# A change to a kernel

A Trainium2 kernel in raw Bass for eight cores. Each change is traced through the code before it is run; then its result is given, and at the end why.

## The inputs

From the reference program:

~~~python
kernel_name = 'mk_perceiver_d1_seqx_r4_063c63'
~~~

The reference program's inputs, by name, type and shape, before any split over the cores:

~~~text
x: float32 [4, 256, 256]
ctx_1024: float32 [4, 4096, 256]
mask_BxS2_bf0: bool [4, 4096]
L0_xattn_Wq: float32 [256, 256]
L0_xattn_bq: float32 [256]
L0_xattn_Wkv: float32 [256, 512]
L0_xattn_bkv: float32 [512]
L0_xattn_Wout: float32 [256, 256]
L0_xattn_bout: float32 [256]
L0_attn_Wq: float32 [256, 256]
L0_attn_Wk: float32 [256, 256]
L0_attn_Wv: float32 [256, 256]
L0_attn_Wo: float32 [256, 256]
L0_attn_W_gamma: float32 [16]
L0_attn_b_gamma: float32 [16]
L0_attn_W_lambda: float32 [16]
L0_attn_b_lambda: float32 [16]
L0_ffn_gate_w: float32 [8, 256]
L0_ffn_wg: float32 [8, 128, 256]
L0_ffn_wu: float32 [8, 128, 256]
L0_ffn_wd: float32 [8, 256, 128]
L0_ffn_sg: float32 [128, 256]
L0_ffn_su: float32 [128, 256]
L0_ffn_sd: float32 [256, 128]
~~~

## The kernel

This version passes the check below. Parts that the changes do not touch are left out, as marked.

~~~python
from contextlib import ExitStack
import numpy as np
import concourse.bass as bass
import concourse.mybir as mybir
F32 = mybir.dt.float32
F32R = mybir.dt.float32r
BF16 = mybir.dt.bfloat16
U8 = mybir.dt.uint8
ALU = mybir.AluOpType
ACT = mybir.ActivationFunctionType
AX = mybir.AxisListType
CORES = 8
P = 128
B, T, D = 4, 256, 256
S = 4096
H, HD = 16, 16
NC = D // P
NQ = T // P
OWN = 1
CH = 512
NCH = S // CH
KT = S // P
HP = P // HD
PAIRS = H // 2
HALF = S // 2
STEPS_PAIR = 16
STEPS = PAIRS * STEPS_PAIR
BLOCKS = 2 * NQ * NCH
ROW = 64
AUX = 3
USED = AUX + 3 * HD
K_PARTS = (0, 0, 1)
SLOTS = 6
PROBS = 4
RAW = 2
PARTS = 4
LAG = 2
LOWS = 4
SCALE = HD ** -0.5
LN_EPS = 1e-5
NORM_EPS2 = 1e-24
E, F = 8, 128
GROUPS = E // 2
HPB = 4
SPLIT_PASSES = [(w, t, c) for c in range(NC) for w, t in ((0, 0), (0, 1), (1, 0))]
FIRST_PIECES = [(0, 0, 2), (1, 0, 2), (0, 2, 4), (1, 2, 4), (0, 4, 6), (1, 4, 6), (0, 6, 7), (0, 7, 8), (1, 6, 8)]
CB = 2 * NQ
PRE_MORE = 2
WOVEN = 4 * (NCH - 3) + 4
M_STEPS = STEPS - STEPS_PAIR - 4
def make_units():
    units, steps = [], []
    def add(what, b0, blocks, step):
        units.append((what, b0, blocks))
        steps.append(step)
    first = [(p, b) for p, c0, c1 in FIRST_PIECES for b in range(CB * c0, CB * c1)]
    early = CB * sum(c1 - c0 for _, c0, c1 in FIRST_PIECES[:-1]) + 2 * PRE_MORE
    for pair, b in first[0:early:2]:
        add(pair, b, 2, None)
    left = first[early:]
    left += [(p, b) for p in range(2, PAIRS) for b in range(BLOCKS)]
    turned, at, total = 0, 0, len(left)
    while at < total or turned < PAIRS:
        step = at * M_STEPS // total if at < total else max(M_STEPS, STEPS_PAIR * (turned + 1) + 3)
        wide = len(units) % 2 == 0
        if turned < PAIRS and step >= STEPS_PAIR * (turned + 1) + 3 and (not wide or at == total):
            add("turn", turned, 0, step)
            turned += 1
            continue
        pair, b = left[at]
        n = 2 if wide and at + 1 < total and left[at + 1][0] == pair else 1
        add(pair, b, n, step)
        at += n
    return units, steps
UNITS, UNIT_STEP = make_units()
LAST_UNIT = {p: max(n for n, u in enumerate(UNITS) if u[0] == p) for p in range(PAIRS)}
TURN_UNIT = {u[1]: n for n, u in enumerate(UNITS) if u[0] == "turn"}
PIECE_START = {(p, CB * c0) for p, c0, _ in FIRST_PIECES}
STEP_UNITS = {s: [n for n, at in enumerate(UNIT_STEP) if at == s] for s in range(STEPS + 4)}
PRE_UNITS = UNIT_STEP.count(None)
WARM = {"first": 26, "rows": 2, "between": 2, "lead": 10, "last": 2, "turn": 2, "on": 11, "ln2": 19, "copy": 3, "qv": 8, "ln3": 14}
def build(nc, x, ctxT_in, mask, carry_in, Wq, Wk, Wv, Wout, cols_in, rows_all, AqT, AkT, AvT, AoT, gateT, guT, downT, out):
    with ExitStack() as top:
        sems = {}
        def sem(name):
            if name not in sems:
                sems[name] = top.enter_context(nc.semaphore(name))
            return sems[name]
        def sb(name, shape, dt=F32, scope=top):
            return scope.enter_context(nc.sbuf_tensor(name, shape, dt))
        ps = top.enter_context(nc.psum_tensor("ps", [P, 8, 512], F32))
        x_sb = sb("x_sb", [P, NQ, D])
        ident = sb("ident", [P, P])
        identb = sb("identb", [P, P], BF16)
        stats = sb("stats", [P, NQ, 6])
        mv = sb("mv", [P, NQ, 2])
        veps = sb("veps", [P, NQ])
        rstd = sb("rstd", [P, NQ])
        newt = sb("newt", [P, NQ])
        mhalf = sb("mhalf", [P, NQ])
        head_row = sb("head_row", [P, HP])
        block_mask = sb("block_mask", [P, HP, HD])
        spread = sb("spread", [H, H, HD])
        scratch = ExitStack()
        q_high = [sb(f"q_high{i}", [P, T], F32R, scope=scratch) for i in range(2)]
        scratch.close()
        starts = sb("starts", [P, HPB, P])
        carry = sb("carry", [H, 1])
        bc = sb("bc", [P, 2 * D + 4 * H])
        bv_bc, bout_bc = bc[:, 0:D], bc[:, D:2 * D]
        gl_bc = bc[:, 2 * D:2 * D + 4 * H].rearrange("p (i h) -> p i h", i=4)
        scrap = sb("scrap", [P, 1])
        scratch = ExitStack()
        sxn = sb("sxn", [P, NQ, D], scope=scratch)
        scratch.close()
        wout_sb = sb("wout_sb", [P, NC, D])
        scratch = ExitStack()
        q_cut = [sb(f"q_cut{i}", [P, T], scope=scratch) for i in range(2)]
        scratch.close()
        o_un = sb("o_un", [P, H, NQ, HD + 1])
        region = ExitStack()
        ctx_high = [sb(f"ctx_high{i}", [P, NC, CH], F32R, scope=region) for i in range(PARTS)]
        ctx_low = [sb(f"ctx_low{i}", [P, NC, CH], F32R, scope=region) for i in range(PARTS)]
        region.close()
        late = ExitStack()
        third = [sb(f"kslot{4 + i}", [P, HALF], F32R, scope=late) for i in range(2)]
        aqT = sb("aqT", [P, NC, D], scope=late)
        akT = sb("akT", [P, NC, D], scope=late)
        avT = sb("avT", [P, NC, D], scope=late)
        aoT = sb("aoT", [P, NC, D], scope=late)
        one_head = sb("one_head", [H, H, P], scope=late)
        late.close()
        sb("region", [P, 2 * PARTS * NC * CH])
        keys = ExitStack()
        kp0 = sb("kp0", [P, 2, S], F32R, scope=keys)
# ... lines 136 to 150 left out
        late_p = [sb(f"pT{i}", [P, 4, T], scope=loop) for i in range(2, PROBS)]
        cols = sb("cols", [P, NC + PAIRS + 1], scope=loop)
        bk_col, bq_col, low_col = cols[:, 0:NC], cols[:, NC:NC + PAIRS], cols[:, NC + PAIRS:NC + PAIRS + 1]
        mask_u8 = sb("mask_u8", [KT, P], U8, scope=loop)
        mrow = sb("mrow", [KT, P], scope=loop)
# ... lines 156 to 164 left out
        scratch = ExitStack()
        wqx = sb("wqx", [P, NC, PAIRS * P], scope=scratch)
        scratch.close()
        kslot3 = sb("kslot3", [P, HALF], F32R, scope=loop)
        kslot = [kslot0, kslot1, kslot2, kslot3, *third]
        qall = sb("qall", [P, PAIRS, T], F32R, scope=loop)
        accS = sb("accS", [P, T], scope=loop)
        pm = sb("pm", [P, PAIRS * BLOCKS], scope=loop)
        nm = sb("nm", [P, 2, 2 * NQ], scope=loop)
        mt = sb("mt", [P, 2, NQ, P], scope=loop)
# ... lines 175 to 222 left out
        NCK = 2 * NCH
        FILL = 16 * 2 * len(K_PARTS)
        LATE = (7 + HPB) * 16
        def key_bank(c):
            return 4 if c == 1 else 2
        def unit_bank(n):
            return 6 if n % 2 else 4
        def half_slot(pair, half):
            return (2 * pair + half) % SLOTS
        def low_done(c):
            return (sem("ctx_low_first"), c + 1) if c < LOWS else (sem("ctx_low_rest"), c - LOWS + 1)
        @block.sync
        def _(sp):
            def load_chunk(c):
                if c >= RAW:
                    sp.wait_ge(*low_done(c - RAW))
                sp.dma_start(ctx_raw[c % RAW][:, :, :], ctxT_in[c]).then_inc(sem(f"ctx_loaded{c % RAW}"), 16)
            def key_rows(pair, dst, dst_lo, lo, hi, done):
                g, p0 = divmod(2 * pair, HP)
                for a in range(2):
                    for r, part in enumerate(K_PARTS):
                        row = ROW * a + AUX + HD * r
                        sp.dma_start(dst[row:row + HD, dst_lo:dst_lo + hi - lo].bitcast(F32),
                                     kp[g][p0 + a:P:HP, part, lo:hi].bitcast(F32)).then_inc(done, 16)
            def piece(pair, c0, c1):
                sp.wait_ge(sem("k_low"), NC * c1)
                key_rows(pair, kslot[half_slot(pair, c0 // 4)], c0 * CH % HALF, c0 * CH, c1 * CH, sem(f"piece{pair}_{c0}"))
            def fill(pair, half):
                i = half_slot(pair, half)
                key_rows(pair, kslot[i], 0, half * HALF, (half + 1) * HALF, sem(f"slot_filled{i}"))
            def mask_rows(half):
                sp.wait_ge(sem("slot_ones"), 2 * half + 2)
                for a in range(2):
                    sp.dma_start(kslot[half][ROW * a:ROW * a + 1, :].bitcast(F32).rearrange("o (c k) -> o c k", k=P),
                                 mrow[half * KT // 2:(half + 1) * KT // 2, :]).then_inc(sem(f"aux_rows{half}"), 16)
            def copy_aux(half, i):
                sp.wait_ge(sem(f"aux_rows{half}"), 32)
                for a in range(2):
                    sp.dma_start(kslot[i][ROW * a:ROW * a + AUX, :].bitcast(F32),
                                 kslot[half][ROW * a:ROW * a + AUX, :].bitcast(F32)).then_inc(sem(f"aux_rows{i}"), 16)
# ... lines 263 to 282 left out
            piece(1, 2, 4)
            sp.wait_ge(sem("q_done"), PAIRS)
            mask_rows(1)
            copy_aux(1, 3)
# ... lines 287 to 296 left out
            for dst, src in ((aqT, AqT), (akT, AkT), (avT, AvT), (aoT, AoT)):
                sp.dma_start(dst[:, :, :], src.rearrange("(c p) n -> p c n", p=P)).then_inc(sem("late_loaded"), 16)
            for pair in range(3, PAIRS):
                for half in range(2):
                    sp.wait_ge(sem("s2_done"), STEPS_PAIR * (pair - 3) + STEPS_PAIR // 2 * (half + 1))
                    fill(pair, half)
                if pair == 4:
# ... lines 304 to 320 left out
        def _(pool):
# ... lines 322 to 330 left out
            def slot_ones(half):
                for a in range(2):
                    pool.memset(kslot[half][ROW * a:ROW * a + AUX, :].bitcast(F32), 1.0).then_inc(sem("slot_ones"), 1)
                    pool.wait_ge(sem("slot_ones"), 2 * half + a + 1)
            pool.wait_ge(sem("mt_ones"), 1)
            slot_ones(0)
            def inverse_root(name, n):
                pool.wait_ge(sem(name + "_var"), 1)
                pool.tensor_tensor(rstd[:, 0:n], veps[:, 0:n], mhalf[:, 0:n], ALU.pow).then_inc(sem(name + "_root"), 1)
            def split_low(c):
                pool.wait_ge(sem("ctx_highs"), c + 1)
                if c >= PARTS:
                    pool.wait_ge(sem("v_proj"), 2 * (c - PARTS + 1))
                pool.tensor_tensor(ctx_low[c % PARTS][:, :, :], ctx_raw[c % RAW][:, :, :], ctx_high[c % PARTS][:, :, :].bitcast(F32),
                                   ALU.subtract).then_inc(sem("ctx_low_rest"), 1)
            def query_cut(pair):
                pool.wait_ge(sem("q_high"), pair + 1)
                if pair >= 2:
                    pool.wait_ge(sem("q_done"), pair - 1)
                pool.tensor_scalar(q_cut[pair % 2][:, :], q_high[pair % 2][:, :].bitcast(F32), low_col, 1.0, ALU.mult,
                                   ALU.mult).then_inc(sem("q_cut"), 1)
            pool.wait_ge(sem("wq_loaded"), 16)
            pool.wait_ge(sem("wqx_zero"), 1)
            for r in range(len(K_PARTS)):
                pool.tensor_copy(wqx[:, :, :].rearrange("p c (h e) -> p c h e", e=ROW)[:, :, :, AUX + HD * r:AUX + HD * (r + 1)],
                                 wq_sb[:, :, :].rearrange("p c (h e) -> p c h e", e=HD)).then_inc(sem("wqx_ready"), 1)
# ... lines 357 to 360 left out
            pool.wait_ge(sem("cols_loaded"), 16)
            for pair in range(PAIRS):
                query_cut(pair)
            split_low(4)
            split_low(5)
            pool.wait_ge(sem("q_done"), PAIRS)
            slot_ones(1)
            split_low(6)
# ... lines 369 to 403 left out
            def last_constants():
# ... lines 405 to 415 left out
                pool.memset(ao_pad[:, :, :], 0.0).then_inc(sem("ao_padded"), 1)
            for pair in range(PAIRS):
                split_max(pair)
                if pair == 1:
# ... lines 420 to 426 left out
        def _(pe):
            def transpose(dst, src, idt, **k):
                return pe.matmul(dst, src, idt, start=True, stop=True, is_transpose=True, **k)
            def turn_tiles(name, bank, src):
                for c in range(NC):
                    for t in range(NQ):
                        m = transpose(ps[:, bank, (c * NQ + t) * P:(c * NQ + t + 1) * P], src[:, t, c * P:(c + 1) * P], ident[:, :])
                m.then_inc(sem(name + "_turned"), 1)
            def keep_warm(n, bank):
                for _ in range(n):
                    pe.matmul(ps[:, bank, :], identb[:, :], identb[:, :].unsqueeze(1).broadcast_to([P, 4, P]), start=True, stop=True)
            def project_keys(c, g):
                if g == 0:
                    pe.wait_ge(*low_done(c))
                if c >= 2:
                    pe.wait_ge(sem("k_low"), (1 if c == 2 else 2 * c - 1) + g)
                for n, (wi, ti, dc) in enumerate(SPLIT_PASSES):
                    part = (ctx_high, ctx_low)[ti][c % PARTS]
                    m = pe.matmul(ps[:, key_bank(c) + g, :], wk[wi][:, dc, g * P:(g + 1) * P], part[:, dc, :],
                                  start=n == 0, stop=n == len(SPLIT_PASSES) - 1)
                m.then_inc(sem("k_proj"), 1)
            def project_values(c, half):
                if c == 0:
                    pe.wait_ge(sem("wv_low"), 1)
                else:
                    pe.wait_ge(sem("v_evacuated"), 2 * c - 1 + half)
                for j in range(2):
                    t = 2 * half + j
                    for n, (wi, ti, dc) in enumerate(SPLIT_PASSES):
                        part = (ctx_high, ctx_low)[ti][c % PARTS]
                        m = pe.matmul(ps[:, half, j * D:(j + 1) * D], part[:, dc, t * P:(t + 1) * P], wv[wi][:, dc, :],
                                      start=n == 0, stop=n == len(SPLIT_PASSES) - 1)
                m.then_inc(sem("v_proj"), 1)
            def project_queries(pair):
                if pair >= 2:
                    pe.wait_ge(sem("q_done"), pair - 1)
                for c in range(NC):
                    m = pe.matmul(ps[:, 6 + pair % 2, 0:T], wqx[:, c, pair * P:(pair + 1) * P], sxnT[:, c, :],
                                  start=c == 0, stop=c == NC - 1)
                m.then_inc(sem("q_proj"), 1)
            def max_block(pair, b, bank):
                kc, qt, a = b // 4, b // 2 % 2, b % 2
                rows = slice(ROW * a, ROW * a + USED)
                return pe.matmul(ps[:, bank, :], qall[rows, pair, qt * P:(qt + 1) * P],
                                 kslot[half_slot(pair, kc // 4)][rows, kc % 4 * CH:(kc % 4 + 1) * CH], start=True, stop=True)
            def unit(n):
                what, b0, blocks = UNITS[n]
                bank = unit_bank(n)
                if n >= 2:
                    pe.wait_ge(sem("unit_read"), n - 1)
                else:
                    pe.wait_ge(sem("q_done"), PAIRS)
                if what == "turn":
                    turn_acc(b0, bank)
                    return
                for b in range(b0, b0 + blocks):
                    if (what, b) in PIECE_START:
                        pe.wait_ge(sem(f"piece{what}_{b // CB}"), FILL)
                        pe.wait_ge(sem(f"aux_rows{half_slot(what, b // 16)}"), 32)
                    elif what >= 2 and b % 16 == 0:
                        i = half_slot(what, b // 16)
                        pe.wait_ge(sem(f"slot_filled{i}"), FILL * ((what - 2) // 3 + 1))
                        pe.wait_ge(sem(f"aux_rows{i}"), 32)
                    m = max_block(what, b, bank + b - b0)
                m.then_inc(sem("unit_filled"), 1)
            def turn_acc(pair, bank):
                pe.wait_ge(sem("acc_copied"), pair + 1)
                for qt in range(NQ):
                    m = transpose(ps[:, bank, qt * P:(qt + 1) * P], accS[:, qt * P:(qt + 1) * P], ident[:, :])
                m.then_inc(sem("unit_filled"), 1)
            def turn_max(pair):
                pe.wait_ge(sem("mt_parts"), 2 * pair + 2)
                if pair:
                    pe.wait_ge(sem("exp_done"), STEPS_PAIR * pair - 1)
                else:
                    pe.wait_ge(sem("v_evacuated"), NCK)
                for qt in range(NQ):
                    m = transpose(ps[:, 0, qt * P:(qt + 1) * P], mt[:, pair % 2, qt, :], ident[:, :])
                m.then_inc(sem("mt_turned"), 1)
            def scores(s):
                pair, u = divmod(s, STEPS_PAIR)
                if u == 0:
                    pe.wait_ge(sem("qrow_ready"), 2 * pair + 2)
                if s == 0:
                    pe.wait_ge(sem("v_evacuated"), NCK)
                    pe.wait_ge(sem("k_low"), NCK)
                if s >= 2:
                    pe.wait_ge(sem("exp_done"), s - 1)
                for j in range(2):
                    kt = 2 * u + j
                    for a in range(2):
                        rows = slice(ROW * a, ROW * a + USED)
                        m = pe.matmul(ps[:, 2 * (s % 2) + a, j * T:(j + 1) * T],
                                      kslot[half_slot(pair, kt // 16)][rows, kt % 16 * P:(kt % 16 + 1) * P], qall[rows, pair, :],
                                      start=True, stop=True)
                m.then_inc(sem("s2_done"), 1)
            def weigh(s):
                pair, u = divmod(s, STEPS_PAIR)
                pe.wait_ge(sem("exp_done"), s + 1)
                if s == 0:
                    pe.wait_ge(sem("acc_zero"), 1)
                    pe.wait_ge(sem("v_ones"), 1)
                if u == 0 and pair:
                    pe.wait_ge(sem("acc_copied"), pair)
                for i in range(4):
                    m = pe.matmul(ps[32 * i:32 * i + HD + 1, 7, 0:T], vall[:, 2 * pair + i // 2, 2 * u + i % 2, :],
                                  pT[s % PROBS][:, i, :], start=u == 0, stop=u == STEPS_PAIR - 1, tile_position=(0, 32 * i))
                m.then_inc(sem("pv_done"), 1)
            pe.wait_ge(sem("ident_ready"), 1)
            keep_warm(WARM["first"], 0)
            pe.wait_ge(sem("wk_low"), 1)
            for c in range(2):
                for g in range(NC):
                    project_keys(c, g)
            pe.wait_ge(sem("ident_ready"), 2)
            pe.wait_ge(sem("ln1_normed"), NQ)
            turn_tiles("ln1", 7, sxn)
            pe.wait_ge(sem("wqx_ready"), len(K_PARTS))
            pe.wait_ge(sem("ln1T_ready"), 1)
            project_queries(0)
            project_queries(1)
            project_keys(2, 0)
            project_queries(2)
            project_queries(3)
            project_values(0, 0)
            project_queries(4)
            project_queries(5)
            project_values(0, 1)
            project_queries(6)
            project_queries(7)
            project_keys(2, 1)
            for c in range(3, NCH):
                for i in range(2):
                    project_keys(c, i)
                    project_values(c - LAG, i)
                    unit(4 * (c - 3) + 2 * i)
                    unit(4 * (c - 3) + 2 * i + 1)
            for c in range(NCH - LAG, NCH):
                for i in range(2):
                    project_values(c, i)
                    unit(WOVEN - 4 + 2 * (c - NCH + LAG) + i)
            pe.wait_ge(sem("k_low"), NCK)
            for n in range(WOVEN, PRE_UNITS):
                keep_warm(WARM["between"], 2)
                unit(n)
            keep_warm(WARM["lead"], 2)
            turn_max(0)
            for s in range(0, STEPS + 4, 2):
                boundary = s % STEPS_PAIR == 0 and 0 < s < STEPS
                if boundary:
                    for n in STEP_UNITS[s]:
                        unit(n)
                if s < STEPS:
                    scores(s)
                if not boundary:
                    for n in STEP_UNITS[s]:
                        unit(n)
                if s < STEPS:
                    scores(s + 1)
                for n in STEP_UNITS[s + 1]:
                    unit(n)
                if M_STEPS <= s < STEPS:
                    pe.wait_ge(sem("unit_read"), LAST_UNIT[PAIRS - 1] + 1)
                    for _ in range(WARM["last"]):
                        max_block(PAIRS - 1, 1, 5)
                if 2 <= s <= STEPS:
                    weigh(s - 2)
                    weigh(s - 1)
                if s % STEPS_PAIR == STEPS_PAIR - 2 and s < STEPS - 2:
                    turn_max(s // STEPS_PAIR + 1)
                    keep_warm(WARM["turn"], 1)
            keep_warm(WARM["on"], 3)
            pe.wait_ge(sem("on_ready"), 1)
            turn_tiles("on", 0, on)
            keep_warm(WARM["copy"], 3)
            pe.wait_ge(sem("onT_ready"), 1)
            pe.wait_ge(sem("wout_loaded"), 16)
            for t in range(NQ):
                for c in range(NC):
                    m = pe.matmul(ps[:, 1, t * D:(t + 1) * D], onT[:, c, t * P:(t + 1) * P], wout_sb[:, c, :],
                                  start=c == 0, stop=c == NC - 1)
            m.then_inc(sem("x_proj"), 1)
            keep_warm(WARM["ln2"], 3)
            pe.wait_ge(sem("late_loaded"), LATE)
            pe.wait_ge(sem("ln2_normed"), NQ)
            turn_tiles("ln2", 2, xn2)
            keep_warm(WARM["copy"], 3)
            pe.wait_ge(sem("ln2T_ready"), 1)
            for t in range(NQ):
                for c in range(NC):
                    m = pe.matmul(ps[:, 3, t * D:(t + 1) * D], xn2T[:, c, t * P:(t + 1) * P], akT[:, c, :],
                                  start=c == 0, stop=c == NC - 1)
            m.then_inc(sem("rk_proj"), 1)
            for i, w in enumerate((aqT, avT)):
                for g in range(NC):
                    for c in range(NC):
                        m = pe.matmul(ps[:, 5, (2 * i + g) * P:(2 * i + g + 1) * P], w[:, c, g * P:(g + 1) * P],
                                      xn2T[:, c, OWN * P:T], start=c == 0, stop=c == NC - 1)
            m.then_inc(sem("qv_proj"), 1)
            for c in range(NC):
                m = pe.matmul(ps[:, 4, 0:D], xn2T[:, c, 0:P], avT[:, c, :], start=c == 0, stop=c == NC - 1)
            m.then_inc(sem("vf_proj"), 1)
            def affinity(hg):
                pe.wait_ge(sem("q_placed"), HPB * (hg + 1))
                pe.matmul(ps[:, (0, 1, 6, 7)[hg], :], vT[:, hg // 2, :], qd[:, HPB * hg:HPB * (hg + 1), :],
                          start=True, stop=True).then_inc(sem("affinity"), 1)
            keep_warm(WARM["qv"], 6)
            pe.wait_ge(sem("vT_ready"), 1)
            affinity(0)
            pe.wait_ge(sem("rho_ready"), 1)
            for t in range(NQ):
                m = transpose(ps[0:H, 2, t * P:(t + 1) * P], sm["rho"][:, t * H:(t + 1) * H], ident[:, :])
            m.then_inc(sem("rho_turned"), 1)
            affinity(1)
            pe.wait_ge(sem("rhoT_ready"), 2)
            def decay_rows(hg):
                if hg == 0:
                    pe.wait_ge(sem("rk_squared"), 1)
                if hg == 1:
                    pe.wait_ge(sem("vf_ready"), 1)
                for hh in range(HPB):
                    m = pe.matmul(ps[:, (3, 4, 5, 2)[hg], hh * P:(hh + 1) * P], one_head[:, HPB * hg + hh, :], rho_cut[:, :],
                                  start=True, stop=True)
                m.then_inc(sem("decay_rows"), 1)
            decay_rows(0)
            keep_warm(WARM["rows"], 7)
# ... lines 653 to 701 left out
            m.then_inc(sem("logits"), 1)
            for n, i in enumerate((GROUPS, 0, 1, 2, 3)):
                width = 256 if i == GROUPS else 512
                for c in range(NC):
                    m = pe.matmul(ps[:, (0, 1, 2, 3, 4)[i], 0:width], xn3T[:, c, :], gu[:, c, i * 512:i * 512 + width],
                                  start=c == 0, stop=c == NC - 1)
                m.then_inc(sem("gu_done"), 1)
            def turn_hidden(experts, bank):
                for n, e in enumerate(experts):
                    m = transpose(ps[:, bank, n * P:(n + 1) * P], h_sb[:, e, :], ident[:, :])
                m.then_inc(sem("h_turned"), 1)
            def down(experts):
                for e in experts:
                    m = pe.matmul(ps[:, 7, 0:D], hT[:, e, :], wd[:, e, :], start=e == E, stop=e == E - 1)
                return m
            pe.wait_ge(sem("h_ready"), 1)
            turn_hidden((E,), 5)
            for i in range(GROUPS):
                pe.wait_ge(sem("h_ready"), 2 * i + 3)
                turn_hidden((2 * i, 2 * i + 1), (6, 0, 1, 2)[i])
                if i == 0:
                    pe.wait_ge(sem("logits_read"), 1)
                    pe.wait_ge(sem("hT_ready"), 1)
                    down((E,))
                else:
                    pe.wait_ge(sem("hT_ready"), i + 1)
                    down((2 * i - 2, 2 * i - 1))
# ... lines 729 to 731 left out
        def _(act):
            def copy(dst, src):
                return act.activation(dst, src, ACT.Copy)
            act.dma_start(cols[:, :], cols_in).then_inc(sem("cols_loaded"), 16)
            act.dma_start(wq_sb[:, :, :], Wq).then_inc(sem("wq_loaded"), 16)
            def split_high(c):
                act.wait_ge(sem(f"ctx_loaded{c % RAW}"), 16 * (c // RAW + 1))
                if c >= PARTS:
                    act.wait_ge(sem("v_proj"), 2 * (c - PARTS + 1))
                copy(ctx_high[c % PARTS][:, :, :], ctx_raw[c % RAW][:, :, :]).then_inc(sem("ctx_highs"), 1)
            def key_high(c, g):
                act.wait_ge(sem("k_proj"), 2 * c + g + 1)
                act.activation(kp[g][:, 0, c * CH:(c + 1) * CH], ps[:, key_bank(c) + g, :], ACT.Identity,
                               bias=bk_col[:, g:g + 1]).then_inc(sem("k_high"), 1)
            def values(c, half):
                act.wait_ge(sem("v_proj"), 2 * c + half + 1)
                kt = 4 * c + 2 * half
                copy(vall[:, :, kt:kt + 2, 0:HD].rearrange("p h k e -> p k h e"),
                     ps[:, half, :].rearrange("p (k h e) -> p k h e", k=2, h=H)).then_inc(sem("v_evacuated"), 1)
            def query_high(pair):
                act.wait_ge(sem("q_proj"), pair + 1)
                if pair >= 2:
                    act.wait_ge(sem("q_cut"), pair - 1)
                act.activation(q_high[pair % 2][:, :], ps[:, 6 + pair % 2, 0:T], ACT.Identity,
                               bias=bq_col[:, pair:pair + 1]).then_inc(sem("q_high"), 1)
# ... lines 757 to 793 left out
            def qrow(pair):
                act.wait_ge(sem("mt_turned"), pair + 1)
                for a in range(2):
                    copy(qall[ROW * a:ROW * a + AUX, pair, :], ps[ROW * a:ROW * a + AUX, 0, 0:T]).then_inc(sem("qrow_ready"), 1)
            qrow(0)
            for s in range(STEPS + 2):
                pair, u = divmod(s, STEPS_PAIR)
                if s < STEPS:
                    act.wait_ge(sem("s2_done"), s + 1)
                    if s >= PROBS:
                        act.wait_ge(sem("pv_done"), s - PROBS + 1)
                    act.activation(pT[s % PROBS][:, :, :], ps[:, 2 * (s % 2):2 * (s % 2) + 2, :].rearrange(
                        "p a (j t) -> p (a j) t", j=2), ACT.Exp, scale=SCALE).then_inc(sem("exp_done"), 1)
                if u == 1 and pair >= 1:
                    act.wait_ge(sem("pv_done"), s - 1)
                    if pair >= 2:
                        act.wait_ge(sem("unit_filled"), TURN_UNIT[pair - 2] + 1)
                    copy(accS[:, :], ps[:, 7, 0:T]).then_inc(sem("acc_copied"), 1)
                if u == STEPS_PAIR - 1 and pair + 1 < PAIRS:
                    qrow(pair + 1)
            def turned(name, bank, dst):
                act.wait_ge(sem(name + "_turned"), 1)
                copy(dst[:, :, :], ps[:, bank, :].rearrange("p (c t) -> p c t", c=NC)).then_inc(sem(name + "T_ready"), 1)
            turned("on", 0, onT)
            act.activation(scrap[:, :], ident[:, 0:1], ACT.Sqrt)
            turned("ln2", 2, xn2T)
            act.wait_ge(sem("rk_proj"), 1)
            copy(k_sb[:, :, :], ps[:, 3, :].rearrange("p (q e) -> p q e", q=NQ)).then_inc(sem("rk_ready"), 1)
# ... lines 822 to 826 left out
            act.wait_ge(sem("qT_ready"), 1)
            def place(hg):
                for h in range(HPB * hg, HPB * (hg + 1)):
                    act.activation(qd[:, h, :], qT[:, h // HP, :], ACT.Copy,
                                   scale=head_row[:, h % HP:h % HP + 1]).then_inc(sem("q_placed"), 1)
            act.wait_ge(sem("kn_var"), 1)
            act.activation(sm["t"][:, :], sm["ss"][:, :], ACT.Sqrt).then_inc(sem("kn_sqrt"), 1)
            act.activation(scrap[:, :], ident[:, 0:1], ACT.Exp)
            place(0)
            act.wait_ge(sem("gates"), 2)
            act.activation(sm["eg"][:, :], sm["ug"][:, :], ACT.Exp, scale=-1.0).then_inc(sem("gate_exp"), 1)
            act.activation(sm["el"][:, :], sm["ul"][:, :], ACT.Exp).then_inc(sem("gate_exp"), 1)
            act.wait_ge(sem("vf_proj"), 1)
            copy(v_front[:, :], ps[:, 4, 0:D]).then_inc(sem("vf_ready"), 1)
            place(1)
            act.wait_ge(sem("rho_turned"), 1)
            act.wait_ge(sem("cut_zero"), 1)
            copy(rho_cut[:, 1:P], ps[0:H, 2, P + 1:2 * P]).then_inc(sem("rhoT_ready"), 1)
            copy(rhoT[:, :, :], ps[0:H, 2, 0:T].rearrange("p (q t) -> p q t", q=NQ)).then_inc(sem("rhoT_ready"), 1)
            place(2)
            place(3)
            act.wait_ge(sem("mixed"), 4)
            copy(yT[:, :, :], ps[:, 5, :].rearrange("p (a t) -> p a t", a=4)).then_inc(sem("yT_ready"), 1)
# ... lines 850 to 854 left out
            act.activation(pr[:, :], lg[:, :], ACT.Exp).then_inc(sem("lg_exp"), 1)
            for n, i in enumerate((GROUPS, 0, 1, 2, 3)):
                act.wait_ge(sem("gu_done"), n + 1)
                width = 1 if i == GROUPS else 2
                act.activation(silu[:, 2 * i:2 * i + width, :], ps[:, i, 0:width * F].rearrange("p (e f) -> p e f", e=width),
                               ACT.Silu).then_inc(sem("silu_done"), 1)
            def hidden(experts, bank):
                n = len(experts)
                copy(hT[:, experts[0]:experts[0] + n, :], ps[:, bank, 0:n * P].rearrange("p (e t) -> p e t", e=n)).then_inc(sem("hT_ready"), 1)
            act.wait_ge(sem("h_turned"), 1)
# ... lines 865 to 869 left out
        def _(dve):
            def refine(name, y, v, tmp):
                step = sem(name + "_newton")
                dve.wait_ge(sem(name + "_root"), 1)
                dve.tensor_tensor(tmp, y, y, ALU.mult).then_inc(step, 1)
                dve.wait_ge(step, 1)
                dve.tensor_tensor(tmp, tmp, v, ALU.mult).then_inc(step, 1)
                dve.wait_ge(step, 2)
                dve.tensor_scalar(tmp, tmp, -0.5, 1.5, ALU.mult, ALU.add).then_inc(step, 1)
                dve.wait_ge(step, 3)
                dve.tensor_tensor(y, y, tmp, ALU.mult).then_inc(step, 1)
                dve.wait_ge(step, 4)
            def variance(name, tiles):
                n = len(tiles)
                for i, (src, _) in enumerate(tiles):
                    dve.bn_stats(stats[:, i, :], src).then_inc(sem(name + "_stats"), 1)
                dve.wait_ge(sem(name + "_stats"), n)
                for i in range(n):
                    dve.bn_aggr(mv[:, i, :], stats[:, i, :]).then_inc(sem(name + "_aggr"), 1)
                dve.wait_ge(sem(name + "_aggr"), n)
                dve.tensor_scalar(veps[:, 0:n], mv[:, 0:n, 1], LN_EPS, None, ALU.add).then_inc(sem(name + "_var"), 1)
            def normalise(name, tiles):
                n = len(tiles)
                refine(name, rstd[:, 0:n], veps[:, 0:n], newt[:, 0:n])
                for i, (src, dst) in enumerate(tiles):
                    dve.tensor_scalar(dst, src, mv[:, i, 0:1], rstd[:, i:i + 1], ALU.subtract, ALU.mult).then_inc(sem(name + "_normed"), 1)
            def layer_norm(name, tiles):
                variance(name, tiles)
                normalise(name, tiles)
            def split_low(c):
                dve.wait_ge(sem("ctx_highs"), c + 1)
                dve.tensor_tensor(ctx_low[c][:, :, :], ctx_raw[c % RAW][:, :, :], ctx_high[c][:, :, :].bitcast(F32),
                                  ALU.subtract).then_inc(sem("ctx_low_first"), 1)
            def key_low(c, g):
                cols = slice(c * CH, (c + 1) * CH)
                dve.wait_ge(sem("k_high"), 2 * c + g + 1)
                dve.scalar_tensor_tensor(out=kp[g][:, 1, cols], in0=ps[:, key_bank(c) + g, :], scalar=bk_col[:, g:g + 1],
                                         in1=kp[g][:, 0, cols].bitcast(F32), op0=ALU.add, op1=ALU.subtract).then_inc(sem("k_low"), 1)
            def query(pair):
                dve.wait_ge(sem("q_cut"), pair + 1)
                dve.scalar_tensor_tensor(out=qall[:, pair, :], in0=ps[:, 6 + pair % 2, 0:T], scalar=bq_col[:, pair:pair + 1],
                                         in1=q_cut[pair % 2][:, :], op0=ALU.add, op1=ALU.subtract).then_inc(sem("q_done"), 1)
            def read_unit(n):
                what, b0, blocks = UNITS[n]
                bank = unit_bank(n)
                dve.wait_ge(sem("unit_filled"), n + 1)
                if what == "turn":
                    for a in range(2):
                        m = dve.tensor_reduce(o_un[:, 2 * b0 + a, :, :],
                                              ps[:, bank, 0:T].rearrange("p (q a j c) -> p a q c j", q=NQ, a=2, j=2)[:, a, :, 0:HD + 1, :],
                                              AX.X, ALU.add)
                    m.then_inc(sem("unit_read"), 1)
                    return
                first = what * BLOCKS + b0
                dve.tensor_reduce(pm[:, first:first + blocks], ps[:, bank:bank + blocks, :], AX.X, ALU.max).then_inc(sem("unit_read"), 1)
                if n == LAST_UNIT[what]:
                    dve.wait_ge(sem("unit_read"), n + 1)
                    if what >= 2:
                        dve.wait_ge(sem("mt_parts"), 2 * (what - 1))
                    dve.tensor_reduce(nm[:, what % 2, :], pm[:, what * BLOCKS:(what + 1) * BLOCKS].rearrange("p (c r) -> p r c", r=2 * NQ),
                                      AX.X, ALU.max, negate=True).then_inc(sem("nm_ready"), 1)
            dve.memset(wqx[:, :, :], 0.0).then_inc(sem("wqx_zero"), 1)
            dve.wait_ge(sem("wk_high"), 1)
# ... lines 933 to 942 left out
            dve.wait_ge(sem("mask_loaded"), 16)
            dve.tensor_scalar(mrow[:, :], mask_u8[:, :], -3e38, None, ALU.mult).then_inc(sem("mask_ready"), 1)
            split_low(2)
            key_low(1, 0)
# ... lines 947 to 950 left out
            key_low(2, 0)
            for pair in range(2, PAIRS):
                query(pair)
            key_low(2, 1)
            dve.wait_ge(sem("bc_loaded"), 32)
            dve.tensor_tensor(x_sb[:, :, :], x_sb[:, :, :], bout_bc.unsqueeze(1).broadcast_to([P, NQ, D]),
                              ALU.add).then_inc(sem("xb_ready"), 1)
            for c in range(3, NCH):
                for i in range(2):
                    key_low(c, i)
                    read_unit(4 * (c - 3) + 2 * i)
                    read_unit(4 * (c - 3) + 2 * i + 1)
            for n in range(4 * (NCH - 3), PRE_UNITS):
                read_unit(n)
            dve.wait_ge(sem("unit_read"), PRE_UNITS)
            dve.memset(ps[:, 7, :], 0.0).then_inc(sem("acc_zero"), 1)
            for n in range(PRE_UNITS, len(UNITS)):
                read_unit(n)
            o_q = o_un[:, :, :, :].rearrange("p h q c -> p q h c")
            dve.wait_ge(sem("unit_read"), len(UNITS))
            dve.reciprocal(rden[:, :, :], o_q[:, :, :, HD]).then_inc(sem("rden_ready"), 1)
            dve.wait_ge(sem("rden_ready"), 1)
            dve.tensor_tensor(on[:, :, :].rearrange("p q (h e) -> p q h e", h=H), o_q[:, :, :, 0:HD],
                              rden[:, :, :].unsqueeze(3).broadcast_to([P, NQ, H, HD]), ALU.mult).then_inc(sem("on_mean"), 1)
            dve.wait_ge(sem("on_mean"), 1)
            dve.tensor_tensor(on[:, :, :], on[:, :, :], bv_bc.unsqueeze(1).broadcast_to([P, NQ, D]), ALU.add).then_inc(sem("on_ready"), 1)
            dve.memset(rho_cut[:, 0:1], 0.0).then_inc(sem("cut_zero"), 1)
            dve.wait_ge(sem("x_proj"), 1)
            dve.wait_ge(sem("xb_ready"), 1)
            dve.tensor_tensor(x_sb[:, :, :], ps[:, 1, :].rearrange("p (q e) -> p q e", q=NQ), x_sb[:, :, :], ALU.add).then_inc(sem("x1_ready"), 1)
            dve.wait_ge(sem("x1_ready"), 1)
            layer_norm("ln2", [(x_sb[:, t, :], xn2[:, t, :]) for t in range(NQ)])
            step_n = {}
            def chain(name, ins):
                step_n[name] = step_n.get(name, 0) + 1
                ins.then_inc(sem(name), 1)
                dve.wait_ge(sem(name), step_n[name])
# ... lines 988 to 990 left out
            dve.wait_ge(sem("rk_ready"), 1)
            dve.tensor_reduce(sm["ks"][:, :], heads(k_sb[:, :, :]), AX.X, ALU.add).then_inc(sem("k_sums"), 1)
            dve.wait_ge(sem("rk_squared"), 1)
            dve.tensor_reduce(sm["ss"][:, :], heads(ksq[:, :, :]), AX.X, ALU.add).then_inc(sem("k_sums"), 1)
            dve.wait_ge(sem("k_sums"), 2)
            dve.tensor_scalar(sm["ss"][:, :], sm["ss"][:, :], NORM_EPS2, None, ALU.max).then_inc(sem("kn_var"), 1)
            dve.wait_ge(sem("kn_sqrt"), 1)
            dve.reciprocal(sm["rn"][:, :], sm["t"][:, :]).then_inc(sem("kn_root"), 1)
# ... lines 999 to 1003 left out
            dve.wait_ge(sem("gate_parts"), 2)
            dve.tensor_tensor(hv(sm["ug"]), hv(sm["ug"]), gate(1), ALU.add).then_inc(sem("gates"), 1)
            dve.tensor_tensor(hv(sm["ul"]), hv(sm["ul"]), gate(3), ALU.add).then_inc(sem("gates"), 1)
            dve.wait_ge(sem("gate_exp"), 2)
            chain("gate", dve.tensor_scalar(sm["den"][:, :], sm["eg"][:, :], 1.0, None, ALU.add))
            chain("gate", dve.scalar_tensor_tensor(out=sm["den"][:, :], in0=sm["el"][:, :], scalar=1.0, in1=sm["den"][:, :],
                                                   op0=ALU.add, op1=ALU.mult))
            dve.reciprocal(sm["rho"][:, :], sm["den"][:, :]).then_inc(sem("rho_ready"), 1)
            dve.wait_ge(sem("rho_ready"), 1)
            chain("gate", dve.tensor_scalar(sm["t"][:, :], sm["rho"][:, :], -1.0, 1.0, ALU.mult, ALU.add))
            chain("gate", dve.tensor_tensor(sm["kscale"][:, :], sm["t"][:, :], sm["rn"][:, :], ALU.mult))
            tok_heads = lambda t, q: t[:, q, :].rearrange("p (h e) -> p h e", h=H)
            def scale_keys(q):
                return dve.tensor_tensor(tok_heads(kk, q), tok_heads(k_sb, q),
                                         sm["kscale"][:, q * H:(q + 1) * H].unsqueeze(2).broadcast_to([P, H, HD]), ALU.mult)
            scale_keys(OWN).then_inc(sem("kk_ready"), 1)
            dve.wait_ge(sem("rhoT_ready"), 2)
            dve.tensor_copy(to_end[:, 0:1], carry[:, :]).then_inc(sem("products"), 1)
            dve.tensor_tensor_scan(to_end[:, 1:P], rhoT[:, 0, 0:P - 1], zeros[:, 0:P - 1], carry[:, :], ALU.mult, ALU.add).then_inc(sem("products"), 1)
            dve.tensor_tensor_scan(since[:, :], rhoT[:, OWN, :], zeros[:, :], 1.0, ALU.mult, ALU.add).then_inc(sem("products"), 1)
            flat = lambda t: t.rearrange("p h t -> p (h t)")
            def scan(hg):
                dve.wait_ge(sem("decay_rows"), hg + 1)
                dve.tensor_tensor_scan(flat(dec[hg][:, :, :]), ps[:, (3, 4, 5, 2)[hg], :], flat(starts[:, :, :]), 0.0,
                                       ALU.mult, ALU.add).then_inc(sem("scan_done"), 1)
            def weight(hg):
                dve.wait_ge(sem("affinity"), hg + 1)
                dve.wait_ge(sem("scan_done"), hg + 1)
                dve.tensor_tensor(flat(dec[hg][:, :, :]), flat(dec[hg][:, :, :]), ps[:, (0, 1, 6, 7)[hg], :], ALU.mult).then_inc(sem("weighted"), 1)
# ... lines 1033 to 1050 left out
            dve.wait_ge(sem("y_proj"), 1)
            dve.tensor_tensor(x_sb[:, OWN, :], ps[:, 2, 0:D], x_sb[:, OWN, :], ALU.add).then_inc(sem("x2_ready"), 1)
            dve.wait_ge(sem("x2_ready"), 1)
            layer_norm("ln3", [(x_sb[:, OWN, :], xn3[:, :])])
            dve.wait_ge(sem("logits"), 1)
            dve.tensor_copy(lg[:, :], ps[:, 7, 0:E]).then_inc(sem("logits_read"), 1)
            dve.wait_ge(sem("logits_read"), 1)
            chain("route", dve.tensor_reduce(mx1[:, :], lg[:, :], AX.X, ALU.max))
            dve.tensor_scalar(lg[:, :], lg[:, :], mx1[:, :], None, ALU.subtract).then_inc(sem("lg_shifted"), 1)
            dve.wait_ge(sem("lg_exp"), 1)
            chain("route", dve.tensor_reduce(sum1[:, :], pr[:, :], AX.X, ALU.add))
            chain("route", dve.reciprocal(sum1[:, :], sum1[:, :]))
            chain("route", dve.tensor_scalar(pr[:, :], pr[:, :], sum1[:, :], None, ALU.mult))
            other = pr[:, :].unsqueeze(1).broadcast_to([P, E, E])
            own = pr[:, :].unsqueeze(2).broadcast_to([P, E, E])
# ... lines 1066 to 1068 left out
            chain("route", dve.tensor_tensor(tie[:, :, :], tie[:, :, :], lower[:, :, :], ALU.mult))
            chain("route", dve.tensor_tensor(ahead[:, :, :], ahead[:, :, :], tie[:, :, :], ALU.add))
            chain("route", dve.tensor_reduce(rank[:, :], ahead[:, :, :], AX.X, ALU.add))
            chain("route", dve.scalar_tensor_tensor(out=cw[:, :], in0=rank[:, :], scalar=1.5, in1=pr[:, :], op0=ALU.is_lt, op1=ALU.mult))
            dve.wait_ge(sem("silu_done"), 1)
# ... lines 1074 to 1080 left out
            dve.wait_ge(sem("down_done"), 1)
            dve.tensor_tensor(out_sb[:, :], ps[:, 7, 0:D], x_sb[:, OWN, :], ALU.add).then_inc(sem("out_ready"), 1)
def kernel(x, ctx_1024, mask_BxS2_bf0, L0_xattn_Wq, L0_xattn_bq, L0_xattn_Wkv, L0_xattn_bkv, L0_xattn_Wout, L0_xattn_bout,
           L0_attn_Wq, L0_attn_Wk, L0_attn_Wv, L0_attn_Wo, L0_attn_W_gamma, L0_attn_b_gamma, L0_attn_W_lambda, L0_attn_b_lambda,
# ... lines 1085 to 1092 left out
    tiles = lambda w: w.reshape(NC, P, -1).transpose(1, 0, 2)
    cols = np.zeros((P, NC + PAIRS + 1), np.float32)
    cols[:, 0:NC] = bkv[spread_heads].reshape(NC, P).T
    for i in range(2):
        cols[ROW * i, NC:NC + PAIRS] = 1.0
        for r in range(len(K_PARTS)):
            cols[ROW * i + AUX + HD * r:ROW * i + AUX + HD * (r + 1), NC:NC + PAIRS] = np.asarray(L0_xattn_bq).reshape(PAIRS, 2, HD)[:, i].T
        cols[ROW * i + AUX + HD:ROW * i + AUX + 2 * HD, NC + PAIRS] = 1.0
    shared = {
        "Wq": a(tiles(np.asarray(L0_xattn_Wq))), "Wk": a(tiles(Wkv[:, spread_heads])), "Wv": a(tiles(Wkv[:, D:])),
# ... lines 1103 to 1107 left out
        "gateT": a(np.asarray(L0_ffn_gate_w).T), "guT": a(np.concatenate(gu, axis=1)),
        "downT": a(np.concatenate([np.asarray(L0_ffn_wd).transpose(0, 2, 1), np.asarray(L0_ffn_sd).T[None]])),
    }
    xs, cs, ms = np.asarray(x), np.asarray(ctx_1024), np.asarray(mask_BxS2_bf0)
    maps = []
    for core in range(CORES):
        b, half = divmod(core, 2)
        front, own = xs[b, 0:P][::-1], xs[b, half * P:(half + 1) * P]
        maps.append({"x": a(tiles(np.concatenate([front, own]))),
                     "ctxT": a(cs[b].T.reshape(NC, P, NCH, CH).transpose(2, 1, 0, 3)), "mask": a(ms[b]),
                     "carry": np.full((H, 1), half, np.float32), **shared})
    nc = bacc.Bacc("TRN2", target_bir_lowering=False)
    args = [nc.dram_tensor(f"in_{n}", v.shape, mybir.dt.from_np(v.dtype), kind="ExternalInput").ap()
            for n, v in ((n, maps[0][n]) for n in ("x", "ctxT", "mask", "carry", *shared))]
    o = nc.dram_tensor("own_out", (P, D), F32, kind="ExternalOutput").ap()
    build(nc, *args, o)
    r = run_bass_kernel_spmd(nc, [{f"in_{n}": v for n, v in m.items()} for m in maps], core_ids=list(range(CORES)))
    halves = [r.results[core]["own_out"] for core in range(CORES)]
    return np.stack([np.concatenate(halves[2 * b:2 * b + 2]) for b in range(B)])
~~~

## The check

Each version is built for the chip and then run in the instruction-level simulator with its race detector on. The run must end, and the outputs must be finite and agree with the reference within bounds. A version can fail by a data race, a semaphore race, a deadlock, NaN or inf, wrong values, a read of memory that it has not written, or a refusal by the build. The simulator fills memory that was never written with NaN and refuses most reads of bytes that still belong to an earlier tile.

## Change 1, to the kernel above

~~~diff
--- before.py
+++ after.py
@@ -47,37 +47,46 @@
 CB = 2 * NQ
 PRE_MORE = 2
 WOVEN = 4 * (NCH - 3) + 4
-M_STEPS = STEPS - STEPS_PAIR - 4
+M_STEPS = 110
 def make_units():
-    units, steps = [], []
-    def add(what, b0, blocks, step):
-        units.append((what, b0, blocks))
-        steps.append(step)
+    units, places = [], []
     first = [(p, b) for p, c0, c1 in FIRST_PIECES for b in range(CB * c0, CB * c1)]
     early = CB * sum(c1 - c0 for _, c0, c1 in FIRST_PIECES[:-1]) + 2 * PRE_MORE
     for pair, b in first[0:early:2]:
-        add(pair, b, 2, None)
+        units.append((pair, b, 2))
+        places.append(None)
     left = first[early:]
     left += [(p, b) for p in range(2, PAIRS) for b in range(BLOCKS)]
-    turned, at, total = 0, 0, len(left)
-    while at < total or turned < PAIRS:
-        step = at * M_STEPS // total if at < total else max(M_STEPS, STEPS_PAIR * (turned + 1) + 3)
+    turned, at = 0, 0
+    def add(step, spot):
+        nonlocal turned, at
         wide = len(units) % 2 == 0
-        if turned < PAIRS and step >= STEPS_PAIR * (turned + 1) + 3 and (not wide or at == total):
-            add("turn", turned, 0, step)
+        due = turned < PAIRS and step >= min(STEPS_PAIR * (turned + 1) + 4, STEPS + 2)
+        if due and (not wide or at == len(left)):
+            units.append(("turn", turned, 0))
             turned += 1
-            continue
-        pair, b = left[at]
-        n = 2 if wide and at + 1 < total and left[at + 1][0] == pair else 1
-        add(pair, b, n, step)
-        at += n
-    return units, steps
-UNITS, UNIT_STEP = make_units()
+        elif at < len(left):
+            pair, b = left[at]
+            n = 2 if wide and at + 1 < len(left) and left[at + 1][0] == pair else 1
+            units.append((pair, b, n))
+            at += n
+        else:
+            return
+        places.append((step, spot))
+    for step in range(0, STEPS + 4, 2):
+        add(step, "scores")
+        add(step, "both")
+        if at < len(left) * (step + 2) // M_STEPS:
+            add(step, "weighed")
+        if step % STEPS_PAIR == STEPS_PAIR - 2 and step < STEPS - 2:
+            add(step, "turned")
+    return units, places
+UNITS, UNIT_PLACE = make_units()
 LAST_UNIT = {p: max(n for n, u in enumerate(UNITS) if u[0] == p) for p in range(PAIRS)}
+LAST_BLOCKS = LAST_UNIT[PAIRS - 1]
 TURN_UNIT = {u[1]: n for n, u in enumerate(UNITS) if u[0] == "turn"}
 PIECE_START = {(p, CB * c0) for p, c0, _ in FIRST_PIECES}
-STEP_UNITS = {s: [n for n, at in enumerate(UNIT_STEP) if at == s] for s in range(STEPS + 4)}
-PRE_UNITS = UNIT_STEP.count(None)
+PRE_UNITS = UNIT_PLACE.count(None)
 WARM = {"first": 26, "rows": 2, "between": 2, "lead": 10, "last": 2, "turn": 2, "on": 11, "ln2": 19, "copy": 3, "qv": 8, "ln3": 14}
 def build(nc, x, ctxT_in, mask, carry_in, Wq, Wk, Wv, Wout, cols_in, rows_all, AqT, AkT, AvT, AoT, gateT, guT, downT, out):
     with ExitStack() as top:
@@ -532,6 +541,10 @@
                     m = pe.matmul(ps[32 * i:32 * i + HD + 1, 7, 0:T], vall[:, 2 * pair + i // 2, 2 * u + i % 2, :],
                                   pT[s % PROBS][:, i, :], start=u == 0, stop=u == STEPS_PAIR - 1, tile_position=(0, 32 * i))
                 m.then_inc(sem("pv_done"), 1)
+            def units_at(step, spot):
+                for n, place in enumerate(UNIT_PLACE):
+                    if place == (step, spot):
+                        unit(n)
             pe.wait_ge(sem("ident_ready"), 1)
             keep_warm(WARM["first"], 0)
             pe.wait_ge(sem("wk_low"), 1)
@@ -572,28 +585,24 @@
             keep_warm(WARM["lead"], 2)
             turn_max(0)
             for s in range(0, STEPS + 4, 2):
-                boundary = s % STEPS_PAIR == 0 and 0 < s < STEPS
-                if boundary:
-                    for n in STEP_UNITS[s]:
-                        unit(n)
                 if s < STEPS:
                     scores(s)
-                if not boundary:
-                    for n in STEP_UNITS[s]:
-                        unit(n)
+                units_at(s, "scores")
                 if s < STEPS:
                     scores(s + 1)
-                for n in STEP_UNITS[s + 1]:
-                    unit(n)
-                if M_STEPS <= s < STEPS:
-                    pe.wait_ge(sem("unit_read"), LAST_UNIT[PAIRS - 1] + 1)
+                units_at(s, "both")
+                if s < STEPS and UNIT_PLACE[LAST_BLOCKS][0] < s:
+                    pe.wait_ge(sem("unit_read"), LAST_BLOCKS + 1)
                     for _ in range(WARM["last"]):
                         max_block(PAIRS - 1, 1, 5)
                 if 2 <= s <= STEPS:
                     weigh(s - 2)
+                units_at(s, "weighed")
+                if 2 <= s <= STEPS:
                     weigh(s - 1)
                 if s % STEPS_PAIR == STEPS_PAIR - 2 and s < STEPS - 2:
                     turn_max(s // STEPS_PAIR + 1)
+                    units_at(s, "turned")
                     keep_warm(WARM["turn"], 1)
             keep_warm(WARM["on"], 3)
             pe.wait_ge(sem("on_ready"), 1)
~~~

### Trace

1. The diff, hunk by hunk.
 - `M_STEPS` goes from 108 to 110 (STEPS = 128).
 - `make_units` now records a place `(step, spot)` per unit. The spots are "scores", "both", "weighed" and "turned". A turn becomes due at `min(16*(turned+1)+4, 130)`.
 - `LAST_BLOCKS` is added, `UNIT_STEP` and `STEP_UNITS` go, and `PRE_UNITS` counts `None` places.
 - PE gains `units_at`. Units are issued after scores(s), after scores(s+1), between the two weighs and after `turn_max`.
 - The boundary branch is removed, and the filler `max_block(PAIRS - 1, 1, 5)` has a new condition.
 - Touched: banks 4, 5 and 6, and the order around `unit_read`, `unit_filled`, `acc_copied` and `mt_parts`. No tensor is added.

2. The prefix. NCH = 8, BLOCKS = 32 and CB = 4, so `early` = 4*14 + 4 = 60. That gives 30 units of two blocks, and PRE_UNITS = 30 as before. `left` holds (1,28..31) and pairs 2 to 7, 4 + 192 = 196 blocks. `len(units)` is 30, so the first new unit is wide in banks 4 and 5. From there on, odd units hold at most one block, in bank 6, and never reach bank 7.

3. First trips of the generator.
 - Step 0: unit 30 = (1,28..29), unit 31 = (1,30), at = 3. The test 3 < 196*2//110 = 3 is false.
 - Step 2: unit 32 = (1,31) alone because the pair changes, unit 33 = (2,0), at = 5 < 7, so unit 34 = (2,1..2) in "weighed", at = 7.
 - Step 4: at = 10, target 10, no third.
 - Step 6: 11, 13, then 14 with the third.
 - Step 8: 17, target 17.
 - Step 10: 19, 20, then unit 44 in "weighed" takes blocks 20 and 21.

 Each entry goes to `units` and `places` together, and the early `return` appends to neither, so the lists stay aligned. PE calls the spots in the order in which they were appended, so n is issued in rising order, as `unit_read` ≥ n-1 and the DVE loop need.

4. Does any unit now need a key slot earlier than before? Block (2,0) was at step 4*108//196 = 2, between scores(2) and scores(3); now it follows scores(3). Block (2,16), index 20, was at step 11 after scores(11); now it follows scores(11) and weigh(8). For pair 3, `fill` waits for s2_done ≥ 8, and its first block, index 36, falls near step 18. For pair 7 half 1, `fill` waits for 16*4 + 16 = 80, and index 180 falls near step 100. PE has issued those scores by then. The fill lines of pair 2 are left out, but its units are not moved ahead of those scores. The waits on `slot_filled{i}` and `aux_rows{i}` sit inside the block loop, so a wide unit over block 16 still waits for it.

5. Can `turn_max(pair)` wait for blocks that PE issues only later? It stands at the end of step 16*pair - 2 and waits for `mt_parts` 2*pair+2. Those follow from `nm_ready` of that pair, hence from its last block. The blocks needed are 4 + 32*(pair-1):
 - pair 2 at step 30: 36, target 57;
 - pair 3 at 46: 68, target 85;
 - pair 6 at 94: 164, target 171;
 - pair 7 at 110: 196, target 199, capped by the 196 that exist.

 The last is tight. A normal step adds 3 blocks while the target rises by 3 or 4. A shortfall of one is met by the third unit. A turn in an odd slot leaves 2 blocks from the two base units, and the third adds 1 or 2. The following step can add 4 or 5 with its third unit, so the shortfall stays near one or two. At step 108 the target is 196, and step 110 offers two more slots, three blocks, before `turn_max(7)`. The last block is therefore issued in time. Only "turned" comes after `turn_max`, and by then no block of that pair remains.

6. Turns. `turn_acc(p)` waits for `acc_copied` ≥ p+1. ACT makes that copy at s = 16(p+1)+1, after the exp of that step and after pv_done ≥ 16(p+1). PE issues scores(16(p+1)+1) and weigh(16(p+1)-1) in step 16(p+1), and the turn comes at least four steps on: 20, 36, ..., 116. Turn 7 is due at 130, where at = 196 permits any parity, so it is placed at (130, "scores"). The PE loop reaches 130. ACT runs to s = 129, where u == 1 and pair == 8, and weigh(127) was issued in step 128. All eight turns are placed.

7. The opposite wait: the ACT copy for pair variable q ≥ 2 waits for TURN_UNIT[q-2]+1. For q = 2, ACT is at s = 33 and turn 0 is in step 20. For q = 8, it is at s = 129 and turn 6 is in step 116. The turn precedes in PE order, so there is neither a cycle nor an overwrite of `accS` under the transpose.

8. DVE at LAST_UNIT[p] waits for `mt_parts` ≥ 2(p-1), the parts up to pair p-2. `split_max` is left out, so its waits cannot be checked. The printed side shows pair 3's last block near step 38, while `turn_max(1)` stands at 14 and `turn_max(2)` at 30. The distance is large.

9. Filler matmuls. The wait `unit_read >= LAST_BLOCKS + 1` means that every block unit in bank 5 has been read, and the place test ensures that PE issued that unit in an earlier step. Later turns use bank 4 or 6, so bank 5 has no reader then. The filler reads `qall[rows, 7, ...]`, whose AUX rows `qrow(7)` writes on ACT. Can the two overlap? Any filler in step 110 precedes `turn_max(7)`, and `qrow` waits for `mt_turned` 8. The Trainium skill's TensorE page says that matmuls start and complete in program order. From step 112 the filler follows scores(112), which waits for `qrow_ready` ≥ 16. Both sides are ordered.

10. Units in "weighed" and "turned". Between weigh(s-2) and weigh(s-1), a unit writes bank 4, 5 or 6 while the weighs accumulate in bank 7. The Trainium skill's PSUM page confines the `first_mm` clearing to the bank of the output, so bank 7's sums survive. After `turn_max`, ACT reads bank 0 in `qrow` and the unit writes 4 to 6, guarded by `unit_read` ≥ n-1. That wait covers unit n-2, the last user of the same banks, for turns as well.

11. The removed boundary branch carried no wait of its own. scores(16p) still waits for `qrow_ready` and `exp_done`; its units now come elsewhere. The DVE memset of bank 7 precedes read_unit(30), and weigh(0) waits for `acc_zero`; PE issues only units 30 to 33 before it, and DVE needs none of these to reach the memset.

12. Weighing. No cycle, unordered access or illegal operand was found. The riskiest new access is the last block of pair 7, needed before `turn_max(7)` at step 110; the test `at < len(left) * (step + 2) // M_STEPS` with M_STEPS = 110 closes it. Next is the filler's read of `qall` beside `qrow(7)`, closed by `mt_turned` and `qrow_ready`. The remaining risk lies in the omitted pool lines. The forecast is that the version passes.

Verdict before the run: it passes the check (chance of passing: 90 in 100).

### Result

The version passed the check. It also gave the right result on a Trainium2 chip.

## Why change 1 passed

A near version deadlocked:

~~~text
DeadlockException: Deadlock detected!
simulate(): machine quiescent with 10 timeline(s) still parked — deadlock:
  Core 0: PE waits for PL, PL waits for DVE, DVE waits for PE.
  Core 0: PE is stuck at I-2468 (EventSemaphore, just before kernel.py:438): mt_parts (Sem157) is 14 and must be >= 16. PL I-413 (TensorCopy, kernel.py:389) would add 1, but comes 1 instruction after I-412, where PL is stuck; 1 more instruction would add to it.
  Core 0: PL is stuck at I-412 (EventSemaphore, just before kernel.py:389): nm_ready (Sem158) is 7 and must be >= 8. DVE I-3957 (TensorReduce, kernel.py:938) would add 1, but comes 4 instructions after I-3950, where DVE is stuck.
[cut]
~~~

From that version to this one:

~~~diff
--- before.py
+++ after.py
@@ -48,5 +48,5 @@
 PRE_MORE = 2
 WOVEN = 4 * (NCH - 3) + 4
-M_STEPS = 114
+M_STEPS = 110
 def make_units():
     units, places = [], []
~~~

The tightest place is `turn_max(7)`, which PE issues in the step where `s` is 110. It waits for `mt_parts` >= 16, which needs the eighth `nm_ready`, so PE must already have issued the last block of pair 7.

The line that secures this is `if at < len(left) * (step + 2) // M_STEPS:` with `M_STEPS = 110`. At step 108 the target is 196*110//110 = 196. Counted by hand, the two base units there bring `at` to 195, so the "weighed" unit takes block 196. That is before `turn_max(7)`.

With `M_STEPS = 114` the target at step 110 is only 196*112//114 = 192, and 196 is first demanded at step 112. The generator may therefore leave pair 7 blocks behind `turn_max(7)`. The message shows that ring: PE is stuck with `mt_parts` at 14 of 16, Pool with `nm_ready` at 7 of 8, and DVE waits for PE. The cut message does not name DVE's semaphore; it is likely `unit_filled` for a later unit. The deciding rule comes from the code: PE runs its stream in order, and a wait cannot be met by work placed behind it.

The trace in hindsight. The forecast was right. Step 5 decided it: it asked whether `turn_max` can wait for blocks issued later and singled out pair 7 at step 110. Its reasoning bounds the shortfall instead of running the last trips. The recount gives 192 after step 106 and 196 within step 108, one trip of the loop earlier than the slots it relied on.

One count in step 5 is too general: at step 20 the wide slot takes only the last block of pair 2, so the base units bring 1 block beside turn 0, not 2; the "weighed" unit then brings `at` to 38 against a target of 39, and step 22 makes up the shortfall. Steps 4 and 8 rested partly on left-out fill and `split_max` lines. The result settles those doubts for ordering in the simulator, and the chip run gave right values.

To carry over. When work units are respread over an in-order engine's stream, run the generator by hand up to each wait that needs a group's last unit. Check that the final block is placed before that wait, the last group above all.
